# A change to a kernel

A Trainium2 kernel in Tile. Each change is traced through the code before it is run; then its result is given, and at the end why.

## The kernel

This version passes the check below. Parts that the changes do not touch are left out, as marked.

~~~python
from contextlib import ExitStack
import concourse.bass as bass
import concourse.tile as tile
from concourse import mybir
F32 = mybir.dt.float32
F32R = mybir.dt.float32r
BF16 = mybir.dt.bfloat16
I32 = mybir.dt.int32
AF = mybir.ActivationFunctionType
OP = mybir.AluOpType
AX = mybir.AxisListType
ET = mybir.EngineType
ds = bass.ds
PSUM = bass.MemoryType.PSUM
DRAM = bass.MemoryType.DRAM
P = 128
S = 14
D = 256
H = 4
F = 64
ZW = H * (F + 1)
# ... lines 22 to 26 left out
SLOPE = 0.01
NEG = -1000.0
BIG = 1e30
# ... lines 30 to 40 stand in the diff
    return bass.AP(tensor=ap.tensor, offset=ap.offset + offset, ap=dims)
def group_starts(nsub):
    return list(range(0, nsub, S)) + [nsub]
def gnn(ctx, tc, io, N, E):
    nc = tc.nc
    NSUB = -(-E // P)
    gs = group_starts(NSUB)
    G = len(gs) - 1
    KT = max(1, sum(t >= NSUB - 24 for t in gs[1:-1]))
    GU = NSUB // S
    GB = min(XB_FROM, G)
    NB = -(-N // P)
    NW = (NB + 1) * P
    SP_ = S * P
    def groups(g):
        return range(gs[g], gs[g + 1])
    def rows(t):
        return min(P, E - t * P)
    const = ctx.enter_context(tc.tile_pool(name="const", bufs=1))
    dram = ctx.enter_context(tc.tile_pool(name="dram", bufs=1, space=DRAM))
# ... lines 61 to 65 left out
    dl_tab = dram.tile([NSUB, P], BF16, name="dl_tab")
    nc.scalar.preload_act_table_set("natural_log_exp_and_others")
    src_sb = const.tile([P, NSUB], I32, name="src_sb")
    n0 = gs[1]
# ... lines 70 to 77 stand in the diff
    nc.scalar.dma_start(gf_i, io["gfl"].partition_broadcast(P))
    consts = const.tile([P, 2 * P + 1], F32, name="consts")
    nc.scalar.dma_start(consts, io["consts"])
# ... lines 81 to 96 stand in the diff
    nc.vector.memset(ones3, 1.0)
    gf = const.tile([P, 2 * G], F32, name="gf")
    nc.vector.tensor_copy(gf, gf_i)
    first, last = gf[:, :G], gf[:, G:]
    dloc = const.tile([P, NSUB], F32, name="dloc")
    pen_f = const.tile([P, NSUB + 1], F32, name="pen_f")
    RG = 10
    parts = [(0, 1)] + [(a, min(a + RG, GU)) for a in range(1, GU, RG)]
    parts = [(gs[a], gs[b], first[:, a:b]) for a, b in parts if b <= GU]
    parts += [(gs[g], gs[g + 1], first[:, g:g + 1]) for g in range(GU, G)]
    vio = const.tile([P, 2 * len(parts) + 8], F32, name="vio")
    nc.vector.memset(vio, 0.0)
    def minus_first(out, dst_i, firsts):
        k = firsts.shape[1]
        w = dst_i.shape[1]
        nc.vector.tensor_tensor(out.rearrange("p (g s) -> p g s", g=k), dst_i.rearrange("p (g s) -> p g s", g=k),
                                firsts.unsqueeze(2).to_broadcast([P, k, w // k]), op=OP.subtract)
    def positions(r, pool):
        c0, c1, firsts = parts[r]
        dst_i = pool.tile([P, RG * S], I32, tag="dst_i", name="dst_i")[:, :c1 - c0]
        nc.sync.dma_start(dst_i, io["dst_p"][:, c0:c1])
        yield
        yield
        minus_first(dloc[:, c0:c1], dst_i, firsts)
    def order(r, pool):
        c0, c1, _ = parts[r]
# ... lines 123 to 187 left out
    def tables(psum, wk):
        nc.vector.memset(negs, -BIG)
        nc.vector.tensor_scalar(gout, gf_i[:1, :G], float(N - P), None, op0=OP.min)
        nc.vector.tensor_copy(oidx, fpart[:, G - KT:])
        v0 = 2 * len(parts)
        dg = wk.tile([P, G], F32, tag="hw", name="dg")
        if G > 1:
            nc.vector.tensor_sub(dg[:, :G - 1], first[:, 1:], first[:, :G - 1])
            nc.vector.tensor_scalar(dg[:, :G - 1], dg[:, :G - 1], float(P), None, op0=OP.is_gt)
            nc.vector.tensor_reduce(vio[:, v0:v0 + 1], dg[:, :G - 1], axis=AX.X, op=OP.max)
        if G > KT:
            nc.vector.tensor_scalar(vio[:, v0 + 1:v0 + 2], first[:, G - KT - 1:G - KT], float(N - P), None,
                                    op0=OP.is_gt)
        nc.vector.tensor_scalar(vio[:, v0 + 2:v0 + 3], first[:, G - 1:], float(N - P), None, op0=OP.is_lt)
        nc.vector.tensor_scalar(dg[:, :G], nbs, float(P), None, op0=OP.is_gt)
        nc.vector.tensor_reduce(vio[:, v0 + 3:v0 + 4], dg[:, :G], axis=AX.X, op=OP.max)
        vsum = wk.tile([P, 1], F32, tag="vsum", name="vsum")
        nc.vector.tensor_reduce(vsum, vio, axis=AX.X, op=OP.add)
        nc.sync.dma_start(wc[:, :, :D], io["W_h"].rearrange("(k p) f -> p k f", p=P))
        att = wk.tile([P, 2, D], F32, tag="tt", name="att", bufs=1)
        nc.sync.dma_start(att, io["att"].partition_broadcast(P).rearrange("p (a f) -> p a f", a=2))
        yield
        yield
        ws = wk.tile([P, D], F32, tag="ag", name="ws")
        for k in range(2):
            for a in range(2):
                nc.vector.tensor_mul(ws, wc[:, k, :D], att[:, a, :])
                nc.vector.tensor_reduce(wc[:, k, D + a * H:D + (a + 1) * H],
                                        ws.rearrange("p (h f) -> p h f", h=H), axis=AX.X, op=OP.add)
        yield
        ones_m = wk.tile([P, P], F32, tag="mk", name="ones_m")
        nc.vector.memset(ones_m, 1.0 / D)
        nc.vector.memset(wc[:, :, WX - 1:], 1.0 / D)
        pm = psum.tile([P, WX - 1], F32, tag="pt", name="pm")
        for k in range(2):
            nc.tensor.matmul(pm, ones_m, wc[:, k, :WX - 1], start=(k == 0), stop=(k == 1))
        yield
        for k in range(2):
            nc.vector.tensor_sub(wc[:, k, :WX - 1], wc[:, k, :WX - 1], pm)
        pv = psum.tile([1, 1], F32, tag="pt", name="pv")
        nc.tensor.matmul(pv, vsum, ones_m[:, :1], start=True, stop=True)
        yield
        tf = wk.tile([1, 1], F32, tag="vsum", name="tf")
        nc.vector.tensor_scalar(tf, pv, 0.0, None, op0=OP.is_gt)
        nc.vector.tensor_copy(trips, tf)
    def break_columns():
        h = NSUB // 2
        for c0, c1 in ((1, h), (h, NSUB)):
            nc.vector.tensor_tensor(pen_f[:, c0:c1], dloc[:, c0:c1], dloc[:, c0 - 1:c1 - 1], op=OP.not_equal)
            nc.vector.tensor_scalar(pen_f[:, c0:c1], pen_f[:, c0:c1], -BIG, None, op0=OP.mult)
            yield
        nc.vector.memset(pen_f[:, :GU * S].rearrange("p (g s) -> p g s", s=S)[:, :, 0], -BIG)
        for g in range(GU, G):
            nc.vector.memset(pen_f[:, gs[g]:gs[g] + 1], -BIG)
        nc.vector.memset(pen_f[:, NSUB:], -BIG)
    def break_rows(psum, wk):
        gi = wk.tile([P, 2], I32, tag="gi", name="gi", bufs=1)
        nc.vector.memset(gi, -(1 << 20))
        nc.sync.dma_start(gi[:G, :1], io["gfl"][:G].unsqueeze(1))
        if G > 1:
            nc.sync.dma_start(gi[1:G, 1:], io["gfl"][G:2 * G - 1].unsqueeze(1))
        fl = wk.tile([P, 2, G], F32, tag="fl", name="fl", bufs=1)
        whole = dloc[:, :GU * S].rearrange("p (g s) -> p g s", s=S)
        for c, e in ((0, 0), (1, S - 1)):
            nc.vector.tensor_copy(fl[:, c, :GU], whole[:, :, e])
            for g in range(GU, G):
                t = gs[g] if c == 0 else gs[g + 1] - 1
                nc.vector.tensor_copy(fl[:, c, g:g + 1], dloc[:, t:t + 1])
        pr = psum.tile([P, 2, P], F32, tag="pt", name="pr")
        for c in range(2):
            nc.tensor.transpose(pr[:G, c, :], fl[:, c, :], ident)
        yield
        gf2 = wk.tile([P, 2], F32, tag="gf2", name="gf2", bufs=1)
        nc.vector.tensor_copy(gf2, gi)
        fx = wk.tile([P, P + 1], F32, tag="fx", name="fx", bufs=1)
        lx = wk.tile([P, P + 1], F32, tag="lx", name="lx", bufs=1)
        nc.vector.memset(fx[:G, P:], BIG)
        nc.vector.tensor_copy(fx[:G, :P], pr[:G, 0])
        nc.vector.tensor_sub(lx[:G, :1], gf2[:G, 1:], gf2[:G, :1])
        nc.vector.tensor_copy(lx[:G, 1:], pr[:G, 1])
        yield
        pen = wk.tile([P, 3, P + 1], F32, tag="pen", name="pen", bufs=1)
        nc.vector.memset(pen[:G], 0.0)
        nc.vector.tensor_tensor(pen[:G, 0], fx[:G], lx[:G], op=OP.not_equal)
        nc.vector.tensor_tensor(pen[:G, 1, :P], lx[:G, 1:], lx[:G, :P], op=OP.not_equal)
        nc.vector.tensor_tensor(pen[:G, 2, :P], fx[:G, 1:], fx[:G, :P], op=OP.not_equal)
        nc.vector.tensor_scalar(pen[:G], pen[:G], -BIG, None, op0=OP.mult)
        nc.sync.dma_start(pen_tab, pen[:G].rearrange("g a p -> g (a p)"))
    def place_rows(t0, psum, wk):
        w = min(P, NSUB - t0)
# ... lines 278 to 283 stand in the diff
    def rsqrt_steps(out, var, tmp):
        nc.scalar.activation(out, var, AF.Ln, bias=eps_c)
        nc.scalar.activation(out, out, AF.Exp, scale=-0.5)
        yield
        nc.vector.tensor_mul(tmp, out, out)
        yield
        nc.vector.scalar_tensor_tensor(tmp, var, LN_EPS, tmp, op0=OP.add, op1=OP.mult)
        yield
        nc.vector.tensor_scalar(tmp, tmp, -0.5, 1.5, op0=OP.mult, op1=OP.add)
        yield
        nc.vector.tensor_mul(out, out, tmp)
    def weave(*steps):
        todo = list(steps)
        while todo:
            todo = [s_ for s_ in todo if next(s_, True) is None]
    def rsqrt(*args):
        weave(rsqrt_steps(*args))
    def split3(out, v, pool):
        r = pool.tile(list(v.shape), F32, tag="split", name="split_r")
# ... lines 303 to 312 left out
        for _ in finish_steps(o, ag, h, rstd, pool):
            pass
    def finish_steps(o, ag, h, rstd, pool):
# ... lines 316 to 318 left out
        nc.vector.scalar_tensor_tensor(rd, rd, 0.0, rd, op0=OP.is_le, op1=OP.add)
        nc.vector.reciprocal(rd, rd)
        t = pool.tile([P, D], F32, tag="fin", name="fin")
        nc.vector.tensor_tensor(t.rearrange("p (h f) -> p h f", f=F), ag[:, :, :F],
                                rd.unsqueeze(2).to_broadcast([P, H, F]), op=OP.mult)
        yield
        nc.vector.scalar_tensor_tensor(t, h, rstd, t, op0=OP.mult, op1=OP.add)
# ... lines 326 to 331 left out
        next(steps)
        yield
        weave(steps)
        nc.vector.scalar_tensor_tensor(rs[:, 1:], mv[:, :1], -1.0, rs[:, :1], op0=OP.mult, op1=OP.mult)
        nc.scalar.activation(o, t, AF.Identity, bias=rs[:, 1:], scale=rs[:, :1])
# ... lines 337 to 343 stand in the diff
    cs = list(zip(cuts, cuts[1:]))
    stat = stage.enter_context(tc.tile_pool(name="stat", bufs=1))
    def mlp(hw, h2_dst, pool, pps, parts_=(None,)):
        w = len(parts_) * P
        p1 = pps.tile([P, 2, w], F32, tag="pt", name="p1")
        r1 = pool.tile([P, 2, w], F32, tag="r1", name="r1", bufs=1)
        for m in range(2):
# ... lines 351 to 369 stand in the diff
            if part is not None:
                part(p2[:, :, cols_])
    def part_stats(g, pool):
        def part(p2):
            mk = pool.tile([P, P], F32, tag="mk", name="mk")
            nc.vector.tensor_scalar(mk, iota_r, nbs[:, g:g + 1], None, op0=OP.is_lt)
# ... lines 376 to 380 left out
            for m in range(2):
                nc.vector.scalar_tensor_tensor(pm[:, m], mk, g_mean[:, m, g:g + 1], pm[:, m],
                                               op0=OP.mult, op1=OP.subtract)
                nc.scalar.activation(pm[:, m], pm[:, m], AF.Square, accum_out=g_sq[:, m, g:g + 1])
        return part
    def edge_messages(early, width, src_cols, ea, pool, gp, pe):
        xg = gp.tile([P, 2, D], F32, tag="xg", name="xg")
# ... lines 388 to 391 left out
        pt = pe.tile([P, 2, D], F32, tag="pe", name="pt")
# ... lines 393 to 402 left out
    def merge(m, v, s_, m_, q_, n_, total, d):
# ... lines 404 to 406 left out
        nc.vector.tensor_tensor(d, m_, m.unsqueeze(2).to_broadcast([P, 2, w]), op=OP.subtract)
        nc.vector.tensor_mul(d, d, d)
        nc.vector.tensor_tensor(d, d, n_.unsqueeze(1).to_broadcast([P, 2, w]), op=OP.mult)
        nc.vector.tensor_add(d, d, q_)
        nc.vector.tensor_reduce(v, d, axis=AX.X, op=OP.add)
    def stats_early(pool, wk):
# ... lines 413 to 415 left out
        yield
        if SG > 0:
            rn = pool.tile([P, 1], F32, name="st_rn")
            nc.vector.tensor_reduce(en[:, :1], nbs[:, :SG], axis=AX.X, op=OP.add)
# ... lines 420 to 425 left out
    def stats_of_groups(mv, mp):
        mean, var = mv[:, :, 0], mv[:, :, 1]
        for o, i in ((ST["es"], g_sum), (ST["em"], g_mean), (ST["eq"], g_sq)):
            nc.vector.tensor_copy(o[:, :, SE - G + SG:], i[:, :, SG:])
        merge(mean, var, ST["es"], ST["em"], ST["eq"], ST["en"], 1.0 / N, ST["dif"])
        nc.vector.tensor_scalar(var, var, 1.0 / N, 0.0, op0=OP.mult, op1=OP.max)
# ... lines 432 to 460 stand in the diff
                nc.vector.tensor_add(hw[:, :, 0], hw[:, :, 0], old)
            if g + 1 < G:
                end = nc.values_load(span_i[:1, g:g + 1], engines=[ET.DVE], min_val=0, max_val=P - 1,
                                     skip_runtime_bounds_check_because="the value is clamped")
                new = wk.tile([P, 2], F32, tag="carry", name="carry")
                nc.vector.tensor_scalar(new, pT[:, :, ds(end, 1)].rearrange("p k o -> p (k o)"), keep0[:, g:g + 1],
                                        None, op0=OP.mult)
# ... lines 468 to 474 stand in the diff
            if g < two and g % 2 == 0:
                HW[g + 1] = wk.tile([P, 2, 2 * P], F32, tag="hw", name="hw")
                yield from totals(g, acc, xw, HW[g + 1][:, :, :P])
                return
            hw = HW.pop(g, None)
            if hw is None:
                hw = wk.tile([P, 2, P], F32, tag="hw", name="hw1")
                yield from totals(g, acc, xw, hw)
                both = [g]
# ... lines 484 to 492 stand in the diff
            xw = wk.tile([P, D], F32, tag="xw", name="xw", bufs=3)
            nc.sync.dma_start(xw, io["x"][ds(base, P)])
            return xw
        def first_table():
            b_bc = be_bc.unsqueeze(1).to_broadcast([P, TB, D])
            whole = N // (TB * P) * TB * P
            todo = [(r0, r0 + TB * P, P, TB) for r0 in range(0, whole, TB * P)]
            for r0 in range(whole, N, P):
                todo.append((r0, min(r0 + P, N), min(P, N - r0), 1))
            loaded = []
            wide = pen_f.shape[1] >= TB * D
            for i in range(len(todo) + LEAD):
                if i < len(todo):
                    a0, a1, n, b = todo[i]
                    if wide and i % (LEAD + 1) == 0:
                        xr = pen_f[:, :TB * D].rearrange("p (b d) -> p b d", b=TB)
                    else:
                        xr = gp.tile([P, TB, D], F32, tag="xr", name="xr", bufs=LEAD + (not wide))
                    xr = xr[:n, :b]
                    nc.sync.dma_start(xr, io["x"][a0:a1].rearrange("(p b) d -> p b d", p=n))
                    loaded.append(xr)
                if i >= LEAD:
                    a0, a1, n, b = todo[i - LEAD]
                    xr = loaded.pop(0)
# ... lines 517 to 526 stand in the diff
            for t in range(t0, t1):
# ... lines 528 to 554 stand in the diff
        PT, XG, HL = {}, {}, {}
        def fetch(k):
            g, j0, w = pairs_[k]
            XG[k] = gp.tile([P, 2, D], F32, tag="xg", name="xg")
            for i in range(w):
                t = gs[g] + j0 + i
                nc.gpsimd.indirect_dma_start(
                    out=XG[k][:, i, :], out_offset=None, in_=io["x"] if g < GB else xb_tab,
                    in_offset=bass.IndirectOffsetOnAxis(ap=src_sb[:, t:t + 1], axis=0))
        def features(k):
            g, j0, w = pairs_[k]
            pt = PT[k] = pe.tile([P, 2, D], F32, tag="pe", name="pt")
            if g < GB:
                nc.tensor.matmul(pt[:, :w], ones3, bias3[:, :w], start=True, stop=False)
            for i in range(w):
                nc.tensor.matmul(pt[:, i, :], EA.pop(gs[g] + j0 + i), we_sb, start=not g < GB, stop=(not g < GB or i == w - 1))
        def sums(k):
            g, j0, w = pairs_[k]
            nc.vector.tensor_add(PT[k][:, :w], PT[k][:, :w], XG.pop(k)[:, :w])
        def upper(k):
            g, j0, w = pairs_[k]
            HL[k] = hlp.tile([P, 2, 2, D], F32R, tag="hl", name="hl")
            nc.scalar.activation(HL[k][:, :w, 0], PT[k][:, :w], AF.Relu)
        def lower(k):
            g, j0, w = pairs_[k]
            nc.vector.scalar_tensor_tensor(HL[k][:, :w, 1], PT.pop(k)[:, :w], 0.0, HL[k][:, :w, 0].bitcast(F32),
                                           op0=OP.max, op1=OP.subtract)
        def add_up(k):
            g, j0, w = pairs_[k]
            n = gs[g + 1] - gs[g]
            if j0 == 0:
                ACC[g] = pg.tile([P, 2, D], F32, tag="acc", name="acc")
            hl = HL.pop(k)
            for i in range(w):
                nc.tensor.matmul(ACC[g].rearrange("p a d -> p (a d)"), OH[g][:, j0 + i],
                                 hl[:, i].rearrange("p a d -> p (a d)"), start=(j0 + i == 0), stop=(j0 + i == n - 1))
        K = len(pairs_)
        firsts_ = [k for k in range(K) if pairs_[k][1] == 0]
        lasts_ = [k for k in range(K) if k + 1 == K or pairs_[k + 1][1] == 0]
        TG = max(0, min(G - 3, GB + len(parts) + 2))
        with tc.manual_schedule(engines={ET.DVE, ET.PE, ET.Activation, ET.SP}):
            def run(gen):
                for _ in gen:
# ... lines 598 to 629 stand in the diff
                    if g == GB - 1:
# ... lines 631 to 639 stand in the diff
                    if 1 <= k:
# ... lines 641 to 669 stand in the diff
                    step(rest)
                if g >= GB:
                    step(checks)
                if k < K and g == TG and pairs_[k][1] == 0:
                    while step(side):
# ... lines 675 to 694 stand in the diff
        nc.sync.dma_start(io["h2T"].rearrange("(k p) n -> p k n", p=P), h2T)
    def middle(h2T, stats, ahead=()):
        with ExitStack() as st:
            mp = st.enter_context(tc.tile_pool(name="mp", bufs=1))
            BB = CH // P
            yp = st.enter_context(tc.tile_pool(name="yp", bufs=2))
            zp = st.enter_context(tc.tile_pool(name="zp", bufs=1))
            sm = st.enter_context(tc.tile_pool(name="sm", bufs=3))
            pz = st.enter_context(tc.tile_pool(name="pz", bufs=4, space=PSUM))
# ... lines 704 to 715 left out
            late = [ci for ci, (c0, c1) in enumerate(cs) if not any(a0 <= c0 and c1 <= a1 for a0, a1, _ in ahead)]
# ... lines 717 to 725 left out
            def relus(ci, k):
# ... lines 727 to 729 left out
                nc.scalar.activation(M["hn", ci][:, k, :c1 - c0], h2T[:, k, c0:c1], AF.Relu,
                                     bias=sh[:, k:k + 1], scale=sc[:, k:k + 1])
# ... lines 732 to 749 left out
            def products(ci):
# ... lines 751 to 753 left out
                for b in range((c1 - c0) // P):
                    if b % 2 == 0:
                        qs.append(pz.tile([P, 2, 4 * P], F32, tag="pz", name="q"))
# ... lines 757 to 762 left out
            def tables_out(ci):
# ... lines 764 to 781 left out
                for q, j, n in two:
# ... lines 783 to 786 left out
                    for b in range(n):
                        nc.scalar.activation(zt[:, j + b, :ZW].rearrange("p (h f) -> p h f", f=F + 1)[:, :, :F],
                                             q[:, b, :D].rearrange("p (h f) -> p h f", f=F), AF.Copy,
                                             scale=rr[:, j + b:j + b + 1])
                for z0, z1 in ((c0, min(c1, N // P * P)), (max(c0, N // P * P), min(c1, N))):
                    if z1 > z0:
                        b0, n = (z0 - c0) // P, min(P, z1 - z0)
# ... lines 794 to 805 left out
            with tc.manual_schedule(engines={ET.DVE, ET.PE, ET.Activation, ET.SP}):
# ... lines 807 to 819 left out
                for i in range(nch + 3):
# ... lines 821 to 830 left out
                    next(d, None)
# ... lines 832 to 834 left out
                    if i in late and todo:
                        load(todo.pop(0))
# ... lines 837 to 840 left out
    stage.close()
    with ExitStack() as st:
        one = st.enter_context(tc.tile_pool(name="one2", bufs=1))
        ring = one.tile([P, RING * S, ZR], F32, name="ring")
        ohp = st.enter_context(tc.tile_pool(name="ohp2", bufs=2))
# ... lines 846 to 856 stand in the diff
        for i in range(3):
            d_ = one.tile([H, P + 1], F32, name=f"down{i}")
# ... lines 859 to 861 left out
            downs.append(d_)
            ups.append(u_)
        T = {"slot": 0}
        def size(g):
            return gs[g + 1] - gs[g]
# ... lines 867 to 870 left out
        def gather(g):
            n = size(g)
            slot = T["slot"] if T["slot"] + n <= RING * S else 0
            T["slot"] = slot + n
# ... lines 875 to 879 left out
            T["zg", g] = zg
        def loads(g):
# ... lines 882 to 884 left out
            dlb = ohp.tile([P, SP_], BF16, tag="dlb", name="dlb")
            nc.sync.dma_start(dlb[:, :n * P], dram_view(dl_tab, gs[g] * P, [[0, P], [1, n * P]]))
            edw = wk.tile([P, EW], F32, tag="edw", name="edw", bufs=9)
            nc.sync.dma_start(edw, ed_tab[ds(base, P)])
            T["dlb", g], T["edw", g] = dlb, edw
        def load_pen(g):
# ... lines 891 to 893 left out
            T["pen", g] = pen
        def load_h(g):
            base = nc.values_load(gf_i[:1, g:g + 1], engines=[ET.SP], min_val=0, max_val=N - 1,
                                  skip_runtime_bounds_check_because=IN_RANGE)
            hw = wk.tile([P, 2, P], F32, tag="hw", name="hw2")
            nc.sync.dma_start(hw, hT_tab.rearrange("(k p) n -> p k n", p=P)[:, :, ds(base, P)])
# ... lines 900 to 910 stand in the diff
            nc.scalar.copy(by_head(brk, g), pen_f[:, gs[g]:gs[g + 1]].unsqueeze(1).to_broadcast([P, H, n]))
            nc.scalar.copy(brk[:, H * n:H * n + 1], negs)
# ... lines 913 to 919 stand in the diff
                    yield
                nc.tensor.matmul(pd[:, j].rearrange("p h c -> p (h c)"), ohT[:, j * P:(j + 1) * P],
# ... lines 922 to 934 stand in the diff
            nc.vector.tensor_tensor_scan(out[:, :n], T["brk", g][:, :n], v[:, :n], -BIG, op0=OP.add, op1=OP.max)
        def scan_back(out, v, g):
            n = H * size(g)
            nc.vector.tensor_tensor_scan(out[:, :n][:, ::-1], T["brk", g][:, 1:n + 1][:, ::-1], v[:, :n][:, ::-1],
                                         -BIG, op0=OP.add, op1=OP.max)
        def logits(g):
            n = H * size(g)
            e = wk.tile([P, S * H], F32, tag="e", name="e")
            v = wk.tile([P, S * H], F32, tag="v", name="v")
            nc.vector.tensor_reduce(by_edge(e, g), T.pop(("pd", g))[:, :size(g)], axis=AX.X, op=OP.add)
            nc.vector.tensor_add(by_edge(e, g), by_edge(e, g), T["zg", g][:, :, ZW:])
            nc.vector.scalar_tensor_tensor(e[:, :n], e[:, :n], SLOPE, e[:, :n], op0=OP.mult, op1=OP.max)
            nc.vector.tensor_scalar(v[:, :n], e[:, :n], 0.0, NEG, op0=OP.is_equal, op1=OP.mult)
            nc.vector.tensor_add(v[:, :n], v[:, :n], e[:, :n])
            run = wk.tile([P, S * H], F32, tag="run", name="run")
# ... lines 950 to 956 stand in the diff
        def rows_between(g):
            pen, tr = T.pop(("pen", g)), T.pop(("tr", g))
            down, up = downs[g % 3], ups[g % 3]
            nc.vector.tensor_tensor_scan(down[:, 1:], pen[:, 1, :P], tr[:, 0], down[:, :1], op0=OP.add, op1=OP.max)
            nc.vector.tensor_tensor_scan(up[:, :P][:, ::-1], pen[:, 2, :P][:, ::-1], tr[:, 1][:, ::-1], -BIG,
                                         op0=OP.add, op1=OP.max)
            both = wk.tile([H, 2, P], F32, tag="both", name="both")
            nc.vector.tensor_add(both[:, 0], down[:, :P], pen[:, 0, :P])
# ... lines 965 to 972 stand in the diff
        def maxima(g):
            n, w = H * size(g), size(g)
            top, bk, v = T.pop(("top", g)), T.pop(("bk", g)), T.pop(("v", g))
            ends = by_head(top, g)[:, :, 0:w:w - 1]
            nc.vector.tensor_tensor(ends, ends, bk.rearrange("p c h -> p h c"), op=OP.max)
            run = wk.tile([P, S * H], F32, tag="run2", name="run2")
            scan_on(run, top, g)
# ... lines 980 to 986 stand in the diff
                dm = wk.tile([1, H], F32, tag="dm", name="dm")
                nc.vector.tensor_tensor(dm, bk[:1, 0], by_head(m, g)[:1, :, 0], op=OP.subtract)
                nc.scalar.activation(dm, dm, AF.Exp)
                T["dm", g] = dm
            T.pop(("brk", g))
        def weigh(g, j0, w):
            n = size(g)
            if j0 == 0:
                T["acc", g] = pa.tile([P, H, F + 1], F32, tag="acc", name="acc2")
            y = yp.tile([P, 2, H, F + 1], F32, tag="y", name="y")
            nc.vector.tensor_tensor(
                y[:, :w], T["zg", g][:, j0:j0 + w, :ZW].rearrange("p s (h f) -> p s h f", f=F + 1),
                by_edge(T["ex", g], g)[:, j0:j0 + w].unsqueeze(3).to_broadcast([P, w, H, F + 1]), op=OP.mult)
            for i in range(w):
                nc.tensor.matmul(T["acc", g].rearrange("p h f -> p (h f)"), T["oh", g][:, j0 + i, :],
                                 y[:, i].rearrange("p h f -> p (h f)"), start=(j0 + i == 0), stop=(j0 + i == n - 1))
        def carry(g):
            acc = T["acc", g]
            if g > 0:
                pcs = wk.tile([1, ZW], F32, tag="pcs", name="pcs")
                nc.scalar.copy(pcs, T.pop(("pc", g - 1)))
# ... lines 1008 to 1021 left out
            yield from finish_steps(o, T.pop(("acc", g)), px, T.pop(("edw", g))[:, EW - 1:], wk)
# ... lines 1023 to 1038 left out
        def run(gen):
            for _ in gen:
                pass
        def step(queue):
            while queue:
                if next(queue[0], True) is None:
                    return
                queue.pop(0)
        with tc.manual_schedule(engines={ET.DVE, ET.PE, ET.Activation, ET.SP}):
# ... lines 1048 to 1057 left out
            for i in range(G + 2):
                work = summed(i)
                units = [(g, *u) for g in work for u in pairs(g)]
                hots = [onehots(g) for g in summed(i + 1)]
                outs = [leave(g) for g in summed(i - 1) if ("acc", g) in T]
# ... lines 1063 to 1077 left out
                def some(k, parts=True):
                    for _ in range(min(k, len(units))):
                        weigh(*units.pop(0))
                        if parts:
                            next(parts_, None)
                if i == G - 1 and i > turn + 1:
                    for j in range(len(units)):
                        some(1)
                        if j % 2:
                            step(outs)
                        else:
                            step(hots)
                    while outs or hots:
                        step(outs)
                        step(hots)
                    logits(i)
                    out = [leave(g) for g in work]
                    step(out)
                    step(out)
                    rows_between(i)
                    step(out)
                    continue
# ... lines 1100 to 1106 stand in the diff
                for g in among([i - 1] if i <= turn else []):
                    rows_between(g)
                if i < G:
                    logits(i)
# ... lines 1111 to 1132 stand in the diff
            lo_f = one.tile([P, 1], F32, name="lo_f")
            lo_i = one.tile([P, 1], I32, name="lo_i")
            b_f = one.tile([P, 1], F32, name="b_f")
            nc.vector.memset(b_f, 0.0)
            with tc.For_i(0, NB, 1):
                nc.vector.tensor_scalar(lo_f, b_f, float(N - P), None, op0=OP.min)
                nc.vector.tensor_copy(lo_i, lo_f)
                nc.vector.tensor_scalar(b_f, b_f, float(P), None, op0=OP.add)
                base = nc.values_load(lo_i[:1], engines=[ET.SP, ET.Activation], min_val=0, max_val=N - P,
                                      skip_runtime_bounds_check_because="the value is a minimum with the bound")
                body(lo_f, base)
    def edge_columns(t, lo_f, pool):
# ... lines 1145 to 1148 left out
        dl = pool.tile([P, 1], F32, tag="s_dl", name="s_dl")
        nc.vector.tensor_copy(dl, dc_)
        nc.vector.tensor_sub(dl, dl, lo_f)
        oh = pool.tile([P, P], F32, tag="s_oh", name="s_oh")
        nc.vector.tensor_scalar(oh, iota_r, dl, None, op0=OP.is_equal)
        return sc_, oh
    def slow_first(h2T, lo_f, base):
        with ExitStack() as st:
            pool = st.enter_context(tc.tile_pool(name="sl0", bufs=1))
            pps = st.enter_context(tc.tile_pool(name="sl0p", bufs=1, space=PSUM))
            tot = pool.tile([P, D], F32, name="tot")
            nc.vector.memset(tot, 0.0)
            with tc.For_i(0, NSUB, 1) as t:
                sc_, oh = edge_columns(t, lo_f, pool)
# ... lines 1163 to 1166 left out
                acc = pps.tile([P, D], F32, name="s_acc")
# ... lines 1168 to 1171 left out
            pT = pps.tile([P, 2, P], F32, tag="pt", name="s_pT")
# ... lines 1173 to 1178 left out
    def slow_second(lo_f, base):
        with ExitStack() as st:
            pool = st.enter_context(tc.tile_pool(name="sl1", bufs=1))
            pps = st.enter_context(tc.tile_pool(name="sl1p", bufs=1, space=PSUM))
# ... lines 1183 to 1196 left out
            def logits(t):
                sc_, oh = edge_columns(t, lo_f, pool)
# ... lines 1199 to 1203 left out
                ohT = pool.tile([P, P], BF16, tag="s_ohT", name="s_ohT")
                nc.vector.tensor_scalar(ohT, dbc, fp, None, op0=OP.is_equal)
                pd = pps.tile([P, H, 3], F32, tag="s_pd", name="s_pd")
# ... lines 1207 to 1215 left out
            with tc.For_i(0, NSUB, 1) as t:
                zg, oh, ohT, v = logits(t)
# ... lines 1218 to 1232 left out
            with tc.For_i(0, NSUB, 1) as t:
                zg, oh, ohT, v = logits(t)
                pd = pps.tile([P, H, 3], F32, tag="s_pd", name="s_pdm")
# ... lines 1236 to 1245 left out
                acc = pps.tile([P, ZW], F32, name="s_acc1")
# ... lines 1247 to 1251 left out
    def stats_of_all(h2T):
        def stats(mv, mp):
            cuts = [(c, min(c + 512, N)) for c in range(0, N, 512)]
# ... lines 1255 to 1261 left out
    with tc.For_i(0, redo, 1):
        with tc.tile_pool(name="tab_s", bufs=1) as ts_:
# ... lines 1264 to 1270 left out
def kernel(**inputs):
# ... lines 1272 to 1275 left out
    x, src, dst, ea = a["x"], a["src"], a["dst"], a["edge_attr_128"]
    N, E = x.shape[0], src.shape[0]
    NSUB = -(-E // P)
    starts = group_starts(NSUB)
    EP = NSUB * P
# ... lines 1281 to 1291 left out
    eap = np.zeros((EP, P), ea.dtype)
# ... lines 1293 to 1318 left out
    io = {k[3:]: nc.dram_tensor(k, v.shape, mybir.dt.from_np(v.dtype), kind="ExternalInput").ap()
          for k, v in arrays.items()}
    io["out"] = nc.dram_tensor("out", (N, D), F32, kind="ExternalOutput").ap()
    for k, s in kernel.debug.items():
        io[k] = nc.dram_tensor("out_" + k, s, F32, kind="ExternalOutput").ap()
# ... lines 1324 to 1327 left out
kernel.debug = {}
~~~

## The check

Each version is built for the chip and then run in the instruction-level simulator with its race detector on. The run must end, and the outputs must be finite and agree with the reference within bounds. A version can fail by a data race, a semaphore race, a deadlock, NaN or inf, wrong values, a read of memory that it has not written, or a refusal by the build. The simulator fills memory that was never written with NaN and refuses most reads of bytes that still belong to an earlier tile. Tile gives a tile its slot at its first write; tiles of one tag take their slots in the order in which the code first writes them, while other ready work may be reordered; a deadlock over slots is found when the kernel is built.

## Change 1, to the kernel above

~~~diff
--- before.py
+++ after.py
@@ -30,11 +30,12 @@
 XB_FROM = 8
 TB = 4
 LEAD = 2
+LOOK = 3
 RING = 5
 YB = 8
-SHORT = 9
+SHORT = 7
 XTB = 4
-FIRST = 256
+FIRST = 384
 CH = 512
 IN_RANGE = "the value is an id of a node, which the kinds of inputs bound"
 def dram_view(ap, offset, dims):
@@ -70,8 +71,6 @@
     nc.sync.dma_start(src_sb[:, :n0], io["src_p"][:, :n0])
     we_sb = const.tile([P, D], F32, name="we_sb")
     nc.scalar.dma_start(we_sb, io["W_edge"])
-    be_row = const.tile([1, D], F32, name="be_row")
-    nc.scalar.dma_start(be_row, io["b_edge"])
     be_bc = const.tile([P, D], F32, name="be_bc")
     nc.scalar.dma_start(be_bc, io["b_edge"].rearrange("o d -> (o d)").partition_broadcast(P))
     gf_i = const.tile([P, 2 * G], I32, name="gf_i")
@@ -81,16 +80,17 @@
     ident = consts[:, :P]
     iota_r = consts[:, P:2 * P]
     iota_c = consts[:, 2 * P:2 * P + 1]
-    be3 = const.tile([1, 3, D], BF16, name="be3")
-    br = const.tile([1, D], F32, name="br")
-    nc.vector.tensor_copy(be3[:, 0], be_row)
-    nc.vector.tensor_sub(br, be_row, be3[:, 0])
-    nc.vector.tensor_copy(be3[:, 1], br)
-    nc.vector.tensor_sub(be3[:, 2], br, be3[:, 1])
     bias3 = const.tile([3, 2, D], BF16, name="bias3")
-    for c in range(3):
-        for i in range(2):
-            nc.scalar.dma_start(bias3[c:c + 1, i], be3[:, c])
+    def bias_rows(row):
+        be3 = row[:1, :3 * D // 2].bitcast(BF16).rearrange("p (c d) -> p c d", c=3)
+        br = row[:1, 2 * D:3 * D]
+        nc.vector.tensor_copy(be3[:, 0], be_bc[:1])
+        nc.vector.tensor_sub(br, be_bc[:1], be3[:, 0])
+        nc.vector.tensor_copy(be3[:, 1], br)
+        nc.vector.tensor_sub(be3[:, 2], br, be3[:, 1])
+        for c in range(3):
+            for i in range(2):
+                nc.scalar.dma_start(bias3[c:c + 1, i], be3[:, c])
     nil = const.tile([P, 1, 1], F32, name="nil")
     nc.vector.memset(nil, 0.0)
     ones3 = const.tile([3, P], BF16, name="ones3")
@@ -278,6 +278,7 @@
         pr = psum.tile([P, P], F32, tag="pt", name="pr2")
         nc.tensor.transpose(pr[:w], dloc[:, t0:t0 + w], ident)
         yield
+        yield
         pb = wk.tile([P, P], BF16, tag="pb", name="pb")
         nc.scalar.copy(pb[:w], pr[:w])
         nc.sync.dma_start(dl_tab[t0:t0 + w], pb[:w])
@@ -337,7 +338,7 @@
     stage = ExitStack()
     tab = stage.enter_context(tc.tile_pool(name="tab", bufs=1))
     h2T = tab.tile([P, 2, NW], F32, name="h2T")
-    eap = stage.enter_context(tc.tile_pool(name="eap", bufs=2))
+    eap = stage.enter_context(tc.tile_pool(name="eap", bufs=3))
     cuts = [0] + [min(c0, NB * P) for c0 in range(FIRST, NB * P + CH, CH)]
     if cuts[-1] - cuts[-2] > P:
         cuts.insert(-1, cuts[-1] - P)
@@ -351,19 +352,18 @@
             for k in range(2):
                 nc.tensor.matmul(p1[:, m, :], w1_sb[:, k, m * P:(m + 1) * P], hw[:, k, :w],
                                  start=(k == 0), stop=(k == 1))
-            yield
+            yield 1 if m == 0 else 4
         for m in range(2):
             nc.scalar.activation(r1[:, m, :], p1[:, m, :], AF.Relu, bias=b1_c[:, m:m + 1])
-        yield
         p2 = pps.tile([P, 2, w], F32, tag="pt", name="p2")
         for m in range(2):
             for k in range(2):
                 nc.tensor.matmul(p2[:, m, :], w2_sb[:, k, m * P:(m + 1) * P], r1[:, k, :],
                                  start=(k == 0), stop=(k == 1))
-            yield
+            yield 1 if m == 0 else 4
         for i, part in enumerate(parts_):
             if i:
-                yield
+                yield 1
             cols_ = slice(i * P, (i + 1) * P)
             for m in range(2):
                 nc.scalar.activation(h2_dst(m, i), p2[:, m, cols_], AF.Identity, bias=b2_c[:, m:m + 1])
@@ -432,29 +432,23 @@
         nc.vector.tensor_add(mean, mean, b2_c)
     AHEAD = []
     with ExitStack() as st:
-        gp = st.enter_context(tc.tile_pool(name="gp", bufs=14))
+        gp = st.enter_context(tc.tile_pool(name="gp", bufs=11))
         ldp = st.enter_context(tc.tile_pool(name="ldp", bufs=1))
         wk = st.enter_context(tc.tile_pool(name="wk", bufs=2))
-        hlp = st.enter_context(tc.tile_pool(name="hlp", bufs=4))
-        ohp = st.enter_context(tc.tile_pool(name="ohp", bufs=2))
-        pi = st.enter_context(tc.tile_pool(name="pi", bufs=1, space=PSUM))
-        pe = st.enter_context(tc.tile_pool(name="pe", bufs=4, space=PSUM))
+        hlp = st.enter_context(tc.tile_pool(name="hlp", bufs=6))
+        ohp = st.enter_context(tc.tile_pool(name="ohp", bufs=3))
+        pe = st.enter_context(tc.tile_pool(name="pe", bufs=5, space=PSUM))
         pg = st.enter_context(tc.tile_pool(name="pg", bufs=2, space=PSUM))
         pps = st.enter_context(tc.tile_pool(name="pps", bufs=1, space=PSUM))
-        carried, turned = [None], set()
-        row0 = pi.tile([P, 3 * P], F32, name="row0")
-        iota_p = row0[:, :P]
-        nc.vector.tensor_copy(iota_p, iota_r)
+        carried = [None]
         def totals(g, acc, xw, hw):
             ag = wk.tile([P, D], F32, tag="ag", name="ag")
             nc.vector.scalar_tensor_tensor(ag, xw, opem[:, g:g + 1], acc[:, 1], op0=OP.mult, op1=OP.add)
             nc.vector.tensor_add(ag, ag, acc[:, 0])
-            yield
-            pT = row0[:, P:].rearrange("p (k n) -> p k n", k=2)
+            pT = acc[:, 0].rearrange("p (k n) -> p k n", k=2)
             for k in range(2):
                 nc.tensor.transpose(pT[:, k, :], ag[:, k * P:(k + 1) * P], ident)
-            yield
-            turned.add(g)
+            yield 3
             nc.scalar.copy(hw, pT)
             old = carried[0]
             if old is not None:
@@ -468,7 +462,6 @@
                 if old is not None:
                     nc.vector.scalar_tensor_tensor(new, old, whole0[:, g:g + 1], new, op0=OP.mult, op1=OP.add)
                 carried[0] = new
-            yield
         HW = {}
         def flush(g, acc, xw):
             two = G - G % 2 - 2
@@ -484,9 +477,12 @@
             else:
                 yield from totals(g, acc, xw, hw[:, :, P:])
                 both = [g - 1, g]
+            yield -1
             bases = [nc.values_load(gf_i[:1, q:q + 1], engines=[ET.Activation], min_val=0, max_val=N - 1,
                                     skip_runtime_bounds_check_because=IN_RANGE) for q in both]
             yield from mlp(hw, lambda m, i: h2T[:, m, ds(bases[i], P)], wk, pps, [part_stats(q, wk) for q in both])
+            if len(both) > 1:
+                room[0] = 3
         def window(g):
             base = nc.values_load(gf_i[:1, g:g + 1], engines=[ET.SP], min_val=0,
                                   max_val=N - 1, skip_runtime_bounds_check_because=IN_RANGE)
@@ -517,10 +513,10 @@
                     nc.vector.tensor_tensor(xr, xr, b_bc[:n, :b], op=OP.add)
                     nc.sync.dma_start(xb_tab[a0:a1].rearrange("(p b) d -> p b d", p=n), xr)
                 yield
-        def pieces(m):
-            t0, t1 = gs[2 * m], gs[min(2 * m + 2, G)]
-            ea_t = eap.tile([P, 2 * SP_], F32, tag="ea", name="ea_t")
-            cuts = [0, 2, 8, t1 - t0] if m == 0 else [0, t1 - t0]
+        def pieces(g):
+            t0, t1 = gs[g], gs[g + 1]
+            ea_t = eap.tile([P, SP_], F32, tag="ea", name="ea_t")
+            cuts = [0, 2, 8, t1 - t0] if g == 0 else [0, t1 - t0]
             for c0, c1 in zip(cuts, cuts[1:]):
                 if c1 > c0:
                     nc.sync.dma_start(ea_t[:, c0 * P:c1 * P], io["eaT"][:, (t0 + c0) * P:(t0 + c1) * P])
@@ -528,27 +524,32 @@
                 EA[t] = ea_t[:, (t - t0) * P:(t - t0 + 1) * P]
         def ahead():
             c0 = AHEAD[-1][1] if AHEAD else 0
-            c1 = max([c for c in cuts if c0 <= c <= c0 + SP_], default=c0)
+            c1 = max([c for c in cuts if c0 <= c <= c0 + SP_ // 2], default=c0)
             if c1 > c0:
-                xa = eap.tile([P, 2 * SP_], F32, tag="ea", name="ea_x")
+                xa = eap.tile([P, SP_], F32, tag="ea", name="ea_x")
                 xa = xa[:, :2 * (c1 - c0)].rearrange("p (k n) -> p k n", k=2)
                 nc.sync.dma_start(xa, io["xT"].rearrange("(k p) n -> p k n", p=P)[:, :, c0:c1])
                 AHEAD.append((c0, c1, xa))
         def hot(g):
             n = gs[g + 1] - gs[g]
-            OH[g] = ohp.tile([P, S, P], F32R, tag="oh", name="oh")
+            oh = OH[g] = ohp.tile([P, S, P], F32R, tag="oh", name="oh")
+            if g == 0:
+                nc.vector.tensor_tensor(oh[:, :n], iota_r.unsqueeze(1).to_broadcast([P, n, P]),
+                                        dloc[:, gs[g]:gs[g] + n].unsqueeze(2).to_broadcast([P, n, P]), op=OP.is_equal)
+                return
+            for i in range(n):
+                nc.scalar.activation(oh[:, i], iota_r, AF.Square, bias=dloc[:, gs[g] + i:gs[g] + i + 1], scale=-1.0)
+                if i % 3 == 2:
+                    yield
             h = (n + 1) // 2
             for c0, c1 in ((0, h), (h, n)):
                 if c1 > c0:
-                    dl = dloc[:, gs[g] + c0:gs[g] + c1]
-                    nc.vector.tensor_tensor(OH[g][:, c0:c1], iota_p.unsqueeze(1).to_broadcast([P, c1 - c0, P]),
-                                            dl.unsqueeze(2).to_broadcast([P, c1 - c0, P]), op=OP.is_equal)
+                    nc.scalar.activation(oh[:, c0:c1], oh[:, c0:c1].bitcast(F32), AF.Relu, bias=1.0, scale=-2.0)
                 yield
         def zeros():
             for c0 in range(0, NW, 640):
                 nc.scalar.copy(h2T[:, :, c0:min(c0 + 640, NW)], nil.to_broadcast([P, 2, min(640, NW - c0)]))
-                if c0 % 1280:
-                    yield
+                yield
         pairs_ = [(g, j0, min(2, gs[g + 1] - gs[g] - j0)) for g in range(G) for j0 in range(0, gs[g + 1] - gs[g], 2)]
         EA, OH, ACC, XW = {}, {}, {}, {}
         early = stats_early(stat, wk)
@@ -598,32 +599,44 @@
                     pass
             run(positions(0, ldp))
             pieces(0)
+            bias_rows(gp.tile([P, TB * D], F32, tag="xr", name="row", bufs=LEAD))
             run(hot(0))
             load_rest()
             XW[0] = window(0)
+            if G > 1:
+                pieces(1)
             side = [positions(r, ldp) for r in range(1, len(parts))]
             rest = [first_table()]
             checks = [order(r, ldp) for r in range(len(parts))]
-            hots, flushes, final = iter(()), [], []
+            hots, active, extras, room = iter(()), [], [], [0]
             fill = zeros()
-            extras = [place_rows(t0, pps, wk) for t0 in range(0, NSUB, P)]
-            for f in (0, 1):
-                if f < K:
-                    fetch(f)
-                    features(f)
+            for f in range(min(LOOK, K)):
+                fetch(f)
+                features(f)
             def step(queue):
                 while queue:
                     if next(queue[0], True) is None:
                         return True
                     queue.pop(0)
                 return False
+            def drive(k, hurry):
+                for a in list(active):
+                    if k >= a[0] and (a[2] > 0 or active[0] is a):
+                        a[2] = next(a[1], 0)
+                        if a[2] == 0:
+                            active.remove(a)
+                        else:
+                            a[0] = k + (1 if hurry else abs(a[2]))
+                            if a[2] < 0:
+                                a[2] = -1
             for k in range(K + 2):
                 g = pairs_[min(k, K - 1)][0]
+                hurry = g >= G - 2
                 if k < K and pairs_[k][1] == 0:
                     hots = hot(g + 1) if g + 1 < G else iter(())
-                    if g % 2 == 0 and g + 2 < G:
-                        pieces(g // 2 + 1)
-                    elif g % 2 == 0:
+                    if g + 2 < G:
+                        pieces(g + 2)
+                    else:
                         ahead()
                     if g + 1 < G:
                         XW[g + 1] = window(g + 1)
@@ -631,9 +644,9 @@
                         while step(rest):
                             pass
                 j = k - firsts_[g] if k < K else 99
-                if k + 2 < K:
-                    fetch(k + 2)
-                    features(k + 2)
+                if k + LOOK < K:
+                    fetch(k + LOOK)
+                    features(k + LOOK)
                 if k < K:
                     sums(k)
                     upper(k)
@@ -641,29 +654,27 @@
                         lower(k - 1)
                 elif k == K:
                     lower(k - 1)
-                fresh = k - 2 in lasts_
                 if k >= 2:
                     add_up(k - 2)
                     if k - 2 in lasts_:
-                        run(fill)
                         gg = pairs_[k - 2][0]
-                        flushes.append(flush(gg, ACC.pop(gg), XW.pop(gg)))
-                        if gg == G - 1:
-                            final.append(flushes[-1])
-                        if gg > TG and extras:
-                            flushes.append(extras.pop(0))
+                        active.append([k + (1 if hurry else 4), flush(gg, ACC.pop(gg), XW.pop(gg)), 1])
                 if k == min(2, K - 1):
                     places_rest()
-                if j >= 3:
+                if k == (31 if G > 8 else 1):
+                    run(fill)
+                elif 2 <= k < 31 and k % 3:
+                    next(fill, None)
+                if j >= 1 and k >= 3:
                     next(hots, None)
                 if k < K and pairs_[min(k + 1, K - 1)][0] != g:
                     run(hots)
-                if k < 7:
-                    next(fill, None)
-                if k < K and not (fresh and len(flushes) == 1):
-                    step(flushes)
-                    if len(flushes) > 1 or g >= G - 2:
-                        step(flushes)
+                drive(k, hurry)
+                if room[0]:
+                    room[0] -= 1
+                    if extras and next(extras[0], True) is not None:
+                        extras.pop(0)
+                        room[0] = 0
                 if len(side) >= len(parts) - 1 or not rest:
                     step(side)
                 if 2 <= k < K and k % 2 == 0:
@@ -675,20 +686,17 @@
                         pass
                     while step(checks):
                         pass
-                    flushes.append(tables(pps, wk))
-                    extras = [break_columns(), break_rows(pps, wk)] + extras
+                    extras = [tables(pps, wk), break_columns(), break_rows(pps, wk)]
+                    extras += [place_rows(t0, pps, wk) for t0 in range(0, NSUB, P)]
+                    room[0] = 0
                 if k == K - 1:
                     ahead()
                 if k == max(0, K - 6):
                     run(early)
-            if final and final[0] in flushes:
-                flushes.remove(final[0])
-                while G > 1 and G - 2 not in turned:
-                    step(flushes)
-                for _ in range(3):
-                    next(final[0], None)
-                flushes.append(final[0])
-            for q in (side, rest, checks, flushes, extras):
+            while active:
+                k += 1
+                drive(k, True)
+            for q in (side, rest, checks, extras):
                 while step(q):
                     pass
     if "h2T" in io:
@@ -846,11 +854,10 @@
         wk = st.enter_context(tc.tile_pool(name="wk2", bufs=3))
         yp = st.enter_context(tc.tile_pool(name="yp2", bufs=YB))
         ps = st.enter_context(tc.tile_pool(name="ps2", bufs=1, space=PSUM))
-        pa = st.enter_context(tc.tile_pool(name="pa2", bufs=3, space=PSUM))
-        cst = ps.tile([P, P + 2 * S * H + 4 * H], F32, name="cst")
-        pds = ps.tile([P, 3, S, H, 3], F32, name="pds")
-        iota_p = cst[:, :P]
-        nc.vector.tensor_copy(iota_p, iota_r)
+        pa = st.enter_context(tc.tile_pool(name="pa2", bufs=2, space=PSUM))
+        exs = ps.tile([P, 2, S * H], F32, name="exs")
+        pds = [ps.tile([P, S, H, 3], F32, name=f"pds{i}") for i in range(2)]
+        trbk = ps.tile([P, 2 * P + 4 * H], F32, name="trbk")
         niota = one.tile([P, 1], F32, name="niota")
         nc.vector.tensor_scalar(niota, iota_c, -1.0, None, op0=OP.mult)
         downs, ups = [], []
@@ -900,11 +907,11 @@
             T["hw", g] = hw
         def places(g):
             n = size(g)
-            ohT = ohp.tile([P, SP_], BF16, tag="ohT", name="ohT")
+            ohT = ohp.tile([P, SP_], BF16, tag="ohT", name="ohT", bufs=3)
             nc.scalar.activation(ohT[:, :n * P], T.pop(("dlb", g))[:, :n * P], AF.Square, bias=niota)
             T["ohT", g] = ohT
             yield
-            nc.scalar.activation(ohT[:, :n * P], ohT[:, :n * P], AF.Relu, bias=1.0, scale=-1.0)
+            nc.scalar.activation(ohT[:, :n * P], ohT[:, :n * P], AF.Relu, bias=1.0, scale=-2.0)
         def breaks(g):
             n = size(g)
             brk = wk.tile([P, S * H + 1], F32, tag="brk", name="brk", bufs=5)
@@ -913,7 +920,7 @@
             T["brk", g] = brk
         def dst_parts(g):
             n = size(g)
-            pd = T["pd", g] = pds[:, g % 3]
+            pd = T["pd", g] = pds[g % 2]
             ohT = T.pop(("ohT", g))
             for j in range(n):
                 if j and j % 2 == 0:
@@ -922,13 +929,15 @@
                                  T["edw", g].bitcast(BF16)[:, :3 * H], start=True, stop=True)
         def onehots(g):
             n = size(g)
-            T["oh", g] = ohp.tile([P, S, P], F32, tag="oh", name="oh", bufs=3)
+            oh = T["oh", g] = ohp.tile([P, S, P], F32, tag="oh", name="oh", bufs=3)
+            for i in range(n):
+                nc.scalar.activation(oh[:, i], iota_r, AF.Square, bias=dloc[:, gs[g] + i:gs[g] + i + 1], scale=-1.0)
+                if i % 4 == 3:
+                    yield
             h = (n + 1) // 2
             for c0, c1 in ((0, h), (h, n)):
                 if c1 > c0:
-                    nc.vector.tensor_tensor(
-                        T["oh", g][:, c0:c1], iota_p.unsqueeze(1).to_broadcast([P, c1 - c0, P]),
-                        dloc[:, gs[g] + c0:gs[g] + c1].unsqueeze(2).to_broadcast([P, c1 - c0, P]), op=OP.is_equal)
+                    nc.scalar.activation(oh[:, c0:c1], oh[:, c0:c1], AF.Relu, bias=1.0, scale=-2.0)
                 yield
         def scan_on(out, v, g):
             n = H * size(g)
@@ -950,7 +959,7 @@
             scan_on(run, v, g)
             top = wk.tile([P, S * H], F32, tag="top", name="top")
             scan_back(top, run, g)
-            tr = ps.tile([H, 2, P], F32, tag="tr", name="tr")
+            tr = trbk[:H, :2 * P].rearrange("h (c p) -> h c p", c=2)
             nc.tensor.transpose(tr[:, 0], by_head(top, g)[:, :, size(g) - 1], ident)
             nc.tensor.transpose(tr[:, 1], by_head(top, g)[:, :, 0], ident)
             T["v", g], T["top", g], T["tr", g] = v, top, tr
@@ -965,8 +974,8 @@
             nc.vector.tensor_add(both[:, 1], up[:, 1:], pen[:, 0, 1:])
             if g + 1 < G:
                 nc.scalar.copy(downs[(g + 1) % 3][:, :1], down[:, P:])
-            b0 = P + 2 * S * H + g % 2 * 2 * H
-            bk = cst[:, b0:b0 + 2 * H].rearrange("p (c h) -> p c h", c=2)
+            b0 = 2 * P + g % 2 * 2 * H
+            bk = trbk[:, b0:b0 + 2 * H].rearrange("p (c h) -> p c h", c=2)
             for c in range(2):
                 nc.tensor.transpose(bk[:, c], both[:, c], ident[:H, :H])
             T["bk", g] = bk
@@ -980,7 +989,7 @@
             m = wk.tile([P, S * H], F32, tag="m", name="m")
             scan_back(m, run, g)
             nc.vector.tensor_sub(v[:, :n], v[:, :n], m[:, :n])
-            ex = cst[:, P + (g % 2) * S * H:P + (g % 2 + 1) * S * H]
+            ex = exs[:, g % 2]
             nc.scalar.activation(ex[:, :n], v[:, :n], AF.Exp)
             T["ex", g] = ex
             if g > 0:
@@ -1100,7 +1109,6 @@
                 while out:
                     step(out)
                 step(outs)
-                step(hots)
                 some(1, False)
                 step(spots)
                 step(spots)
@@ -1111,22 +1119,24 @@
                 some(1)
                 step(hots)
                 some(1)
+                step(hots)
                 some(1)
                 step(outs)
+                step(hots)
                 for g in among([i] if i >= turn else []):
                     rows_between(g)
                 some(1)
+                step(hots)
                 step(outs)
                 some(1)
-                step(outs)
                 step(hots)
                 while outs:
                     step(outs)
-                some(len(units))
+                while units or hots:
+                    some(1)
+                    step(hots)
                 for _ in parts_:
                     pass
-                while hots:
-                    step(hots)
     def blocks(body):
         with ExitStack() as st:
             one = st.enter_context(tc.tile_pool(name="slow", bufs=1))
~~~

### Trace

1. Hunks in order.
 - Constants: `LOOK = 3`, `SHORT` 9→7, `FIRST` 256→384.
 - `be_row`, `be3`, `br` leave `const`; `bias_rows(row)` builds `be3` and `br` in a `gp` tile of tag "xr".
 - `place_rows` gets a second yield between transpose and copy.
 - `eap` 2→3 buffers, each now `SP_` wide.
 - `mlp` yields numbers.
 - Pools: `gp` 11, `hlp` 6, `ohp` 3, `pe` 5; `pi`/`row0` removed; `totals` transposes into `acc[:, 0]`.
 - `flush` yields -1 and sets `room`.
 - `pieces` per group, `ahead` half as wide, `hot` on ScalarE, `zeros` yields more.
 - Main loop: `active`, `drive`, `extras`, `room`.
 - Second phase: `exs`, `pds` (two tiles), `trbk`; `pa` 3→2; `ohT` bufs=3; `onehots` on ScalarE; `hots` steps moved.

2. Space. PSUM phase one: `pe` 5 + `pg` 2 + `pps` 1 = 8 banks. Phase two: old `cst`, `pds`, `tr`, three `pa` = 6; new `exs` (448 B), two `pds` (672 B each), `trbk` (1088 B), two `pa` = 6. SBUF phase one: `eap` 28672→21504, xg −6144, `hlp` +8192, `ohp` +7168, consts −3584; net −1536 B. Phase two: `ohT` +3584 against consts −3584. No growth.

3. Bias rows. `be3` takes floats 0..383 of `row` as 768 bf16; `br` takes floats 512..767: disjoint. `be_bc[:1]` is the DMA'd broadcast. The six DMAs write all of `bias3` before `features(0)` in code order. "xr" is asked for with `bufs=LEAD` here and `LEAD + (not wide)` later; these agree only when `pen_f` is at least 1024 wide, and N and E are not printed.

4. One-hot arithmetic. `Square` of `dloc - iota` gives 0 or an integer at least 1; `Relu(1 - 2q)` gives 1 or 0. F32R rounding of q cannot bring it below 1. The second pass reads through `bitcast(F32)` and writes F32R, so the matmul operand is produced as F32R. The bias is a [P,1] SBUF operand, legal on ScalarE. `places` with -2.0 gives the same 0/1.

5. Is `dloc` written before the earlier `hot`? Part 1 takes three steps, k=0,1,2; `hot(1)` first runs at k=3 by `k >= 3`. Parts for groups 11 on finish once `rest` is empty (drained by g=7). For a short last part, `g == TG` drains `side` by group G-3, and `hot(G-1)` runs in group G-2. Closed.

6. Look-ahead. At k, `features(k+3)` follows `lower(k-2)` of the previous trip; live PT are k-1..k+3, five, equal to `pe`. EA holds g, g+1, g+2 in three slots. At g=G-2 the slots are G-2, G-1, xa; at G-1, xa twice and G-1; at K-1 three xa, with every feature already issued. An xa span is at most 896, so 1792 floats = `SP_`. Chunks 0–384–896 fit.

7. `totals` in the acc bank. `ag` reads both halves of `acc`, then the transposes overwrite `acc[:, 0]`; nothing reads the sum later. Flush g is appended at first(g+1)+1, transposes at +4 and copies at +7, which is first(g+2)+1. `ACC[g+2]` is first written at first(g+2)+2. `pg`=2 holds by one trip.

8. Does `pps` (one slot) jam? The -1 yield lets only `active[0]` into `mlp`. With k0 the append trip, p1 starts at k0+8, relu and p2 at +13, parts at +18 and +19, where `room[0] = 3`. Extras run at +19, +20, +21. The next odd flush, appended at +14, reaches p1 at +22. `tables` is six steps, with pm, pv and tf inside one batch; `break_rows` and `place_rows` are three each. No interleaving in the steady state.

9. Near the end, T = first(G-2), even G: flush G-5 ends at T+3 and flush G-3 writes p1 at T+4, amid a batch. For `break_rows` or `place_rows` the pr tile is written at T+3 and freed by a DVE or ScalarE read needing no later PE work, so PE only waits. For `tables`' second batch the PE order would be pm, p1 m=0, pv, p1 m=1, which is a circle. That needs the second batch at T+3, for example G=18 with TG=13. With large G, TG is near 20 and the extras finish long before. With TG=G-3, even G and at least three pairs in the last group, the second batch falls at T+9..T+11 and p1 at T+11 waits only on the `tf` read. The size is not printed, so this stays conditional.

10. Zeros. `run(fill)` at k=31; the first h2T write by flush 1 (k0=15) is at k=33. For G ≤ 8 it runs at k=1. Closed. `tables` borrows tag "hw" only within its first step, when one HW tile is live of two.

11. Phase two. `tr` is one region: `logits(i)` writes it, and `rows_between(i-1)` stands before `logits(i)` for i ≤ turn, `rows_between(i)` after it for i ≥ turn. `bk` keeps g%2 at columns 256..287. `ex` keeps g%2. Each DVE instruction on them has one PSUM input. The Trainium skill warns that engines sharing a PSUM bank collide unless synchronised, and says Tile serialises same-bank pairs within a tensor; `trbk` and `exs` are single tensors.

12. `pds[g % 2]`: `parts_` is drained each iteration and the piece before `logits(i)` is `some(1, False)`, so a group two ahead would not overwrite an unread pd there. What `parts_` holds is left out.

13. `pa` with two slots. `out` in the final branch and the rows order suggest one iteration sums two groups. There the first group has 7 units; six `some(1)` calls precede `while outs`, so the eighth unit comes after the old acc is popped. In the next iteration two accs are live and a third would start at `some(1, False)`, after `while out: step(out)`. Whether `out` holds a leave there is in lines left out; if it does, one acc is freed first. Undecided but plausibly provided for.

14. `hots`: six steps per group, finished by `while units or hots`, whose `some(1)` is harmless when units are empty. `oh` has three slots: at most two groups plus one. Each slot is freed by the previous iteration's matmuls.

15. Weighing: no printed line gives a certain fault. The riskiest accesses are the acc bank reuse, closed by copy at first(g+2)+1 before `add_up`, and the slot cycles of steps 9 and 13, which depend on sizes or unseen lines. The forecast is a pass, with deadlock as the main alternative.

Verdict before the run: it passes the check (chance of passing: 69 in 100).

### Result

The version passed the check.

## Why change 1 passed

A near version deadlocked:

~~~text
DeadlockException: Deadlock detected!
Tile ea_t_4895 (needed by I-4896, InstDMACopy from kernel.py::522) is waiting for a slot of tag 'ea' of pool 'eap' (bufs=3); all of that tag's slots are held by ea_t_4357, ea_t_4536, ea_t_4717.
Tile p1_4809 (needed by I-4811, InstMatmult from kernel.py::353) is waiting for a slot of tag 'pt' of pool 'pps' (bufs=1); all of that tag's slots are held by pm_4780.
[cut]
~~~

From that version to this one:

~~~diff
--- before.py
+++ after.py
@@ -666,5 +666,5 @@
                 elif 2 <= k < 31 and k % 3:
                     next(fill, None)
-                if j >= 1:
+                if j >= 1 and k >= 3:
                     next(hots, None)
                 if k < K and pairs_[min(k + 1, K - 1)][0] != g:
@@ -689,4 +689,5 @@
                     extras = [tables(pps, wk), break_columns(), break_rows(pps, wk)]
                     extras += [place_rows(t0, pps, wk) for t0 in range(0, NSUB, P)]
+                    room[0] = 0
                 if k == K - 1:
                     ahead()
~~~

The easiest place to break is the single `pt` slot of `pps`, shared by `mlp` and the extras. `tables` takes six steps. Its matmul into `pm` is step 4, its reader and `pv` are step 5, and `tf` is step 6. With batches of three from `room[0] = 3`, steps 4 to 6 fall together, and in the steady state the next `p1` comes one trip after the third.

A paired flush appended at trip k0 sets `room[0] = 3` at k0+19, the seventh trip of an even group. If `TG` is odd, its first trip is the next one: the room block lowers room to 1 with no extras, and only then are the extras created. The printed `room[0] = 0` there discards that remainder.

Without that line, `tables` takes step 1 in the leftover trip and steps 2 to 4 in the next batch. The batch ends on `pm`; its reader waits for another batch, which needs an `mlp` to finish, but that `mlp` needs the slot. The message shows it: `p1_4809` waits for the `pps` slot held by `pm_4780`. The `ea` wait is likely a consequence of the same stop. Odd `TG` is inferred from the fit, since sizes are not printed. The `k >= 3` guard is the other differing line; it orders `hot(1)` after the `dloc` of part 1 and does not explain a held `pm`.

On a chip. No chip run of this version is shown, and a pass in the simulator leaves that open.

The trace in hindsight. Step 8 decided it, with the correct k0+19 and k0+22, and it rightly put `pm`, `pv` and `tf` in one batch. It assumed that batches start at step 1; it never tested a remainder of `room` at the trip that creates the extras, nor quoted the added `room[0] = 0`. Recounted, one detail is false: step 11 puts `bk` at columns 256..287, but `trbk` is `2 * P + 4 * H` = 272 columns wide and `b0 = 2 * P + g % 2 * 2 * H`, so `bk` takes columns 256..271. The slip does not touch the verdict, since step 2 counts the tile at its true 1088 B. The pass closes step 9's circle for the sizes that were built, but not for other sizes such as its G=18, TG=13 (not run). Steps 12 and 13 rested on left-out lines, and step 3's buffer count on unprinted sizes; the pass settles these for the built sizes only.

To carry over. When a trip budget keeps a producer and its reader in one batch over a one-slot PSUM tag, check the budget left over at the moment the queue is refilled, not only the steady-state batches.
